# A change to a kernel

A Trainium2 kernel in raw Bass. Each change is traced through the code before it is run; then its result is given, and at the end why.

## The inputs

From the reference program:

~~~python
kernel_name = 'mk_xattn_ffn_d1_seqx_r8_e41e6f'
_drawn_inputs = setup_inputs
def setup_inputs(seed: int=0):
    np.random.seed(seed)
    _w = jnp.asarray
    def _rec_inputs():
        import jax
        import jax.numpy as jnp
        _rk = jax.random.key(seed)
        x = 7.22e-05 + 1 * jax.random.normal(jax.random.fold_in(_rk, 1), (32, 64, 256), jnp.float32)
        _lenS = 64 - jax.random.randint(jax.random.fold_in(_rk, 7), (32,), 0, max(1, 64 // 4) + 1, jnp.int32)
        _lenS2 = 64 - jax.random.randint(jax.random.fold_in(_rk, 8), (32,), 0, max(1, 64 // 4) + 1, jnp.int32)
        _ctx_2048P = jax.random.normal(jax.random.fold_in(_rk, 11), (32, 16, 256), jnp.float32)
        _ctx_2048c = jax.random.dirichlet(jax.random.fold_in(_rk, 511), 0.3 * jnp.ones((16,), jnp.float32), (32, 64))
        _ctx_2048t = jnp.einsum('bsk,bkd->bsd', _ctx_2048c, _ctx_2048P)
        _ctx_2048t = _ctx_2048t * jax.lax.rsqrt(jnp.mean(jnp.square(_ctx_2048t)) + 1e-12) * 0.953939
        ctx_2048 = 4.13588e-05 + 0.999923 * (_ctx_2048t + 0.3 * jax.random.normal(jax.random.fold_in(_rk, 611), (32, 64, 256), jnp.float32))
        return (x, ctx_2048)
    x, ctx_2048 = _rec_inputs()
    def _L0_xattn_setup():
        import jax, jax.numpy as jnp
        import numpy as np
        N_HEAD = 8
        key = jax.random.key(seed)
        k1, k2, k3 = jax.random.split(key, 3)
        b, d, m = (4, 128, 256)
        c, n = (128, 256)
        q = jax.random.normal(k1, (b, d, m), dtype=jnp.float32)
        k = jax.random.normal(k2, (d // d * b, d, n), dtype=jnp.float32).reshape(b, d, n)
        v = jax.random.normal(k3, (b, c, n), dtype=jnp.float32)
        return {'q': q, 'k': k, 'v': v}
    _L0_xattn_all = _L0_xattn_setup()
    _L0_xattn_in = {k: v for k, v in _L0_xattn_all.items() if k in ()}
    del _L0_xattn_all
    def _L0_ffn_setup():
        import jax, jax.numpy as jnp
        import numpy as np
        NUM_EXPERTS = 8
        TOP_K = 2
        EMB = 256
        MLP = 512
        B, S = (4, 128)
        key = jax.random.key(seed)
        ks = jax.random.split(key, 5)
        scale_x = 1.0
        return {'x': jax.random.normal(ks[0], (B, S, EMB), dtype=jnp.float32), 'gate_kernel': jax.random.normal(ks[1], (EMB, NUM_EXPERTS), dtype=jnp.float32) / np.sqrt(EMB), 'w0_kernel': jax.random.normal(ks[2], (NUM_EXPERTS, EMB, MLP), dtype=jnp.float32) / np.sqrt(EMB), 'w1_kernel': jax.random.normal(ks[3], (NUM_EXPERTS, EMB, MLP), dtype=jnp.float32) / np.sqrt(EMB), 'wo_kernel': jax.random.normal(ks[4], (NUM_EXPERTS, MLP, EMB), dtype=jnp.float32) / np.sqrt(MLP)}
    _L0_ffn_all = _L0_ffn_setup()
    _L0_ffn_in = {k: v for k, v in _L0_ffn_all.items() if k in ('gate_kernel', 'w0_kernel', 'w1_kernel', 'wo_kernel')}
    del _L0_ffn_all
    return {'x': x, 'ctx_2048': ctx_2048, 'L0_ffn_gate_kernel': _L0_ffn_in['gate_kernel'], 'L0_ffn_w0_kernel': _L0_ffn_in['w0_kernel'], 'L0_ffn_w1_kernel': _L0_ffn_in['w1_kernel'], 'L0_ffn_wo_kernel': _L0_ffn_in['wo_kernel']}
def setup_inputs(seed=0):
    import zlib
    import numpy as np
    out = dict(_drawn_inputs(seed))
    spreads = {}
    factors = {}
    for name, (base, spread) in spreads.items():
        noise = np.random.default_rng([zlib.crc32(name.encode()), seed]).standard_normal(out[name].shape)
        drawn = base * np.exp(spread * noise) if base else spread * noise
        out[name] = jnp.asarray(drawn.astype(out[name].dtype))
    for name, factor in factors.items():
        out[name] = (out[name] * factor).astype(out[name].dtype)
    return out
~~~

## The kernel

This version passes the check below. Parts that the changes do not touch are left out, as marked.

~~~python
import concourse.bass as bass
from concourse import mybir
from contextlib import ExitStack
def xattn_ffn_kernel(nc, x, ctx_in, gate_w, w0, w1, wo, out):
    f32 = mybir.dt.float32
    f16 = mybir.dt.float16
    bf16 = mybir.dt.bfloat16
    i32 = mybir.dt.int32
    u32 = mybir.dt.uint32
    ALU = mybir.AluOpType
    ACT = mybir.ActivationFunctionType
    AX = mybir.AxisListType
    P = 128
    B, S, M = x.shape
    HD = 8
    T = B * S // P
    ST = T // 2
# ... lines 18 to 35 left out
    E, _, F = w0.shape
    TOPK = 2
# ... lines 38 to 40 left out
    GRAIN = TAILS[-1]
    PER = P // GRAIN
    NT = ((B * S * TOPK + E * (GRAIN - 1)) // GRAIN + PER - 1) // PER
    NMIX = (E * (PER - 1) + PER - 1) // PER
    NTL = NT + NMIX
    NQ = NMIX * PER + NT - NMIX
    EVERY = 4
    AFTER = EVERY * NMIX
    ROUND = 2 ** 12 - P
    GX = 4
    PAY = 2
    WSCALE = 2.0 ** 12
    W_LOADS = 3 * E
    UNITS = ST + 1
# ... lines 55 to 67 stand in the diff
    for g in range(V_EARLY):
        slots["v", g] = len(slots)
    for p in range(PAIRS):
        slots["k", p] = len(slots)
        slots["q", p] = len(slots)
    for i in range(-LEAD, STEPS):
        t, p = i // PAIRS, i % PAIRS
        if i >= 0:
            slots["exp", i, 0] = len(slots)
            slots["exp", i, 1] = len(slots)
        if p == TURN and 0 <= t + 1 < T:
# ... lines 79 to 81 left out
        if (t, p) in rows_at:
            slots["rows", rows_at[t, p]] = len(slots)
        if (t, p) in logits_at:
            slots["logits", logits_at[t, p]] = len(slots)
    for n in range(ST - 1, UNITS):
# ... lines 87 to 89 left out
    with ctx:
        def sb(name, shape, dt=f32):
            return ctx.enter_context(nc.sbuf_tensor(name, shape, dt))
        def sem(name):
            return ctx.enter_context(nc.semaphore(name))
# ... lines 95 to 98 left out
        q_img = nc.dram_tensor("q_img", [3, IMG, PAIRS * 2 * M], f16).ap()
# ... lines 100 to 116 left out
        ident = sb("ident", [P, P])
        identh = sb("identh", [P, P], f16)
# ... lines 119 to 127 left out
        qpart = sb("qpart", [P, QPARTS, 2, M], f16)
        kpart = sb("kpart", [P, KPARTS, 2, M], bf16)
        Q = [sb(f"Q{i}", [P, PAIRS, 2, M], f16) for i in range(3)]
# ... lines 131 to 133 left out
        mp = sb("mp", [P, 2, 2, 2, MXP, PAIRS], f16)
        mrow = sb("mrow", [2 * MXP * PAIRS, 2, M], f16)
# ... lines 136 to 141 left out
        xn = sb("xn", [P, 2, M])
        zero = sb("zero", [1, M])
        mone = sb("mone", [P, T])
        tri = sb("tri", [P, P], f16)
        ones = sb("ones", [P, P], f16)
        iota_e = sb("iota_e", [P, E])
        iota_s = sb("iota_s", [P, P], f16)
        iota_t = sb("iota_t", [P, NTL], f16)
        iota_q = sb("iota_q", [P, NQ], f16)
        masks = sb("masks", [P, KINDS, E], i32)
        token1 = sb("token1", [P, T], f16)
        absent = sb("absent", [P, 2, NT], f16)
        spare = sb("spare", [P, 2, NT], f16)
        spare_own = sb("spare_own", [P, NT], f16)
        spare_any = sb("spare_any", [NT, 1], f16)
        spare_diag = sb("spare_diag", [NT, NT], f16)
# ... lines 158 to 161 left out
        first = pt.rearrange("p s u m -> p (s u m)").bitcast(f16)
# ... lines 163 to 170 left out
        chosen = sb("chosen", [P, TOPK, T])
# ... lines 172 to 174 left out
        wts = sb("wts", [P, TOPK, T])
        pay = sb("pay", [P, PAY, TOPK, T], f16)
        counts = res.rearrange("p u m -> p (u m)").rearrange("p (a t e) -> p a t e", a=4, t=T)
        A, before_t = counts[:, 0:TOPK], counts[:, 3]
        cnt = counts[:, 2].rearrange("p t e -> p (t e)").bitcast(f16)[:, 0:T * E].rearrange("p (t e) -> p t e", e=E)
        last = [a.rearrange("p j u m -> p (j u m)").bitcast(f32).rearrange("p (a u m) -> p a u m", a=n, u=2)
                for a, n in ((K[2][:, 2:PAIRS], 3), (Q[2][:, 0:6], 3))]
        x2_last, inv_last, normed_last = ([last[i // 2][:, a, i % 2, :] for i in range(4)] for a in range(3))
        unperm = sb("unperm", [P, 2, P])
        stats3 = sb("stats3", [P, 4, 6])
        mv3 = sb("mv3", [P, 4, 2])
        veps3 = sb("veps3", [P, 4])
        rstd3 = sb("rstd3", [P, 4])
# ... lines 188 to 195 stand in the diff
        ends = sb("ends", [P, KINDS, E])
        firsts = sb("firsts", [P, KINDS - 1, E])
        moves = sb("moves", [P, len(TAILS), E])
        mixed_i = sb("mixed_i", [P, 2], i32)
        mixed_end = sb("mixed_end", [P, 1])
        slot = sb("slot", [P, TOPK, T])
        slot_i = sb("slot_i", [P, 2, TOPK, T], i32)
        slot_f = sb("slot_f", [P, 2, TOPK, T])
        flat_num = num.rearrange("p u m -> p (u m)")
        over = flat_num[:, 0:len(TAILS) * T * E].rearrange("p (a t e) -> p a t e", t=T, e=E)
        place = flat_num[:, len(TAILS) * T * E:(len(TAILS) + 1) * T * E].rearrange("p (t e) -> p t e", e=E)
        picked = rb.rearrange("p u m -> p (u m)")[:, 0:TOPK * T * E].rearrange("p (k t e) -> p k t e", k=TOPK, e=E)
        work = K[1].rearrange("p j u m -> p (j u m)").bitcast(f32)
        past_mix = work[:, 0:NMIX * PER * (KINDS - 1) * E].rearrange("p (i e) -> p i e", e=(KINDS - 1) * E)
        past_full = work[:, NMIX * PER * (KINDS - 1) * E:NMIX * PER * (KINDS - 1) * E + (NT - NMIX) * E].rearrange("p (i e) -> p i e", e=E)
# ... lines 211 to 215 left out
        n_past = NMIX * PER * (KINDS - 1) * E + (NT - NMIX) * E
        columns = work[:, n_past:n_past + 9 * NTL].rearrange("p (a i) -> p a i", a=9)
        tok, empty, row_of, wlow, rtok, wslot = (columns[:, a] for a in range(6))
        tokg, spare_of, pad_of = (columns[:, a, 0:NT] for a in range(6, 9))
# ... lines 220 to 226 left out
        onehot_s = K[0].rearrange("p j u m -> p (j u m)").bitcast(f16).rearrange("p (k t s) -> p k t s", k=TOPK, t=T)
        rest = q_sb.rearrange("p t m -> p (t m)").bitcast(f16)
        n_oh = TOPK * T * NTL
        onehot_t = rest[:, 0:n_oh].rearrange("p (k t i) -> p k t i", k=TOPK, t=T)
        told = rest[:, n_oh:(1 + PAY) * n_oh].rearrange("p (c k t i) -> p c k t i", c=PAY, k=TOPK, t=T)
# ... lines 232 to 237 left out
        late_sb = xn[:, 0]
        max_ps = [ctx.enter_context(nc.psum_tensor(f"max_ps{i}", [P, 2, 2, M], f32)) for i in range(2)]
        ring_ps = [ctx.enter_context(nc.psum_tensor(f"ring_ps{i}", [P, 2, M], f32)) for i in range(EXPS)]
        pv_ps = ctx.enter_context(nc.psum_tensor("pv_ps", [P, 2, M], f32))
        y_ps = [pv_ps, ring_ps[2]]
# ... lines 243 to 312 left out
        ranks_full = sem("ranks_full")
# ... lines 314 to 317 left out
        chain = sem("chain")
        told_done = sem("told_done")
# ... lines 320 to 344 left out
        spare_turned = sem("spare_turned")
        diag_done = sem("diag_done")
# ... lines 347 to 357 left out
        def flat(a):
            return a.rearrange("p u m -> p (u m)")
        class Slots:
# ... lines 361 to 373 left out
            def has(self, d):
                return not self.peeled or 0 <= self.t + d < NT
        def first_of(s):
            return isinstance(s, int)
        def run_slots(engine, step):
# ... lines 379 to 385 left out
            rounds = (NT - GX - AFTER - 2) // EVERY
# ... lines 387 to 392 left out
            for c in range(AFTER + 2 + EVERY * rounds, NT + 1):
                step(Slots(0, c))
        @block.sync
        def _(sp):
            def store_stack(g):
                if g >= 4:
                    sp.wait_ge(qk_in[g % 3], (g - 1) // 3 * 64)
                for img, part, split in ((k_img, kpart, k_split), (q_img, qpart, q_split)):
                    sp.wait_ge(split, g + 1)
                    for h in range(2):
                        half = slice(64 * h, 64 * h + 64)
                        for a in range(QPARTS):
# ... lines 405 to 408 left out
                            else:
                                src = part[half, a:a + 1].rearrange("r o u m -> r o (u m)").broadcast_to([64, KPARTS, 2 * M])
# ... lines 411 to 453 left out
            def load_num(s):
# ... lines 455 to 461 left out
                sp.dma_start(xn[:, :, :], x_rows[s]).then_inc(num_in, 16)
# ... lines 463 to 465 left out
            def load_rb(s):
# ... lines 467 to 469 left out
                sp.dma_start(rb.rearrange("p u m -> p (u m)"),
                             rden[s][:, None, :].broadcast_to([G, HD, 2 * M])).then_inc(num_in, 16)
# ... lines 472 to 476 left out
            for k in range(3):
                for img, fill in ((k_img, kc), (q_img, kc.bitcast(f16))):
# ... lines 479 to 515 left out
            for n in range(ST - 2, UNITS):
# ... lines 517 to 519 left out
            sp.wait_ge(y_out, NT * 16)
            sp.wait_ge(late_out, NMIX * 16)
        @block.gpsimd
        def _(g):
            g.memset(mhalf[:, :], -0.5).then_inc(pool_fill, 1)
            g.memset(zero[:, :], 0.0).then_inc(zero_fill, 1)
            g.memset(ident[:, :], 0.0).then_inc(pool_fill, 1)
            g.memset(identh[:, :], 0.0).then_inc(pool_fill, 1)
            g.wait_ge(pool_fill, 3)
            for m in (ident, identh):
# ... lines 530 to 534 left out
            def split_k(s):
                k = c_sb[:, 2 * s:2 * s + 2, :]
                to = kpart0 if s == 0 else kpart
# ... lines 538 to 540 left out
                g.tensor_copy(to[:, 0], k).then_inc(k_chain, 1)
                g.wait_ge(k_chain, s * 3 + 1)
                g.tensor_tensor(res[:, :, :], k, to[:, 0], ALU.subtract).then_inc(k_chain, 1)
                g.wait_ge(k_chain, s * 3 + 2)
                g.tensor_copy(to[:, 1], res[:, :, :]).then_inc(k_chain, 1)
                g.wait_ge(k_chain, s * 3 + 3)
                g.tensor_tensor(to[:, 2], res[:, :, :], to[:, 1], ALU.subtract).then_inc(k_split, 1)
# ... lines 548 to 553 left out
            def residual_sum(s):
                g.wait_ge(num_in, (s + 1) * 96)
                g.tensor_tensor(num[:, :, :], num[:, :, :], rb[:, :, :], ALU.mult).then_inc(prod_done, 1)
# ... lines 557 to 560 left out
                g.tensor_tensor(x2, num[:, :, :], xn[:, :, :], ALU.add).then_inc(x2_done, 1)
                g.wait_ge(x2_done, s + 1)
                g.dma_start(xacc_rows[s], x2).then_inc(x2_out, 16)
            def residual_norm(s):
# ... lines 565 to 570 left out
                for u in range(2):
                    last = g.tensor_scalar(normed[:, u, :], x2[:, u, :], mv2[:, u, 0:1], rstd2[:, u:u + 1],
                                           ALU.subtract, ALU.mult)
# ... lines 574 to 595 left out
            for q in range(4):
                o = HD * SLOT_OF_Q[q]
                g.tensor_copy(perm[:, :].rearrange("r (a h x) -> r a h x", a=2, h=2)[:, :, :, o:o + HD],
                              ident[:, :].rearrange("r (h d b a) -> r b a h d", h=2, d=HD, b=4)[:, q]).then_inc(consts, 1)
            of_pair = identh[:, :].rearrange("r (h d j) -> r h j d", h=2, d=HD)
            for b in range(KPARTS + QPARTS):
                for h in range(2):
# ... lines 603 to 605 left out
                    g.tensor_copy(rows, of_pair[:, h, :, None, :].broadcast_to([P, PAIRS, n, HD])).then_inc(pick_done, 1)
# ... lines 607 to 627 left out
            g.iota(iota_q[:, NMIX * PER:], [[P, NT - NMIX]], base=P * NMIX, channel_multiplier=0,
# ... lines 629 to 631 left out
            by_j = ident[:, :].rearrange("r (j x) -> r j x", x=32)
            for q in range(4):
                o = (HD + 1) * (q % 3)
                to = slice(32 * q, 32 * q + 32)
                g.tensor_copy(unperm[:, 0, to].rearrange("r (j d) -> r j d", d=HD), by_j[:, :, o:o + HD]).then_inc(unperm_fill, 1)
                g.tensor_copy(unperm[:, 1, to].rearrange("r (j d) -> r j d", d=HD),
                              by_j[:, :, o + HD:o + HD + 1].broadcast_to([P, 4, HD])).then_inc(unperm_fill, 1)
# ... lines 639 to 667 left out
            for k, t in by_pool:
                g.tensor_scalar(onehot_s[:, k, t, :], iota_s[:, :], slot_f[:, 0, k, t:t + 1], token1f[:, t:t + 1],
                                ALU.is_equal, ALU.mult).then_inc(told_pool, 1)
            def gather(sl):
# ... lines 672 to 675 left out
                g.indirect_dma_start(gx[sl.buf], None, xrow, bass.IndirectOffsetOnAxis(ap=gidx[sl.buf][:, 0:1], axis=0)
                                     ).then_inc(gx_in[sl.buf], 16)
            def scatter(sl):
# ... lines 679 to 683 left out
                g.indirect_dma_start(xacc, bass.IndirectOffsetOnAxis(ap=sidx[sl.par][:, 0:1], axis=0), y_sb[sl.par],
                                     None, compute_op=ALU.add).then_inc(y_out, 16)
            def scatter_late(sl):
# ... lines 687 to 689 left out
                g.indirect_dma_start(xacc, bass.IndirectOffsetOnAxis(ap=late_idx[:, 0:1], axis=0), late_sb,
# ... lines 691 to 707 left out
        def _(a):
            def evac_v(g):
                ps = flat(bank(("v", g))).rearrange("p (b x) -> p b x", x=32)
# ... lines 711 to 717 left out
            def evac_stack(which, p, stack):
                a.wait_ge(ring_full, slots[which, p] + 1)
                a.activation(stack[0:IMG, p].rearrange("r u m -> r (u m)"), flat(bank((which, p)))[0:IMG, :],
                             ACT.Copy).then_inc(ring_read, 1)
            def evac_max(t):
# ... lines 723 to 726 left out
                a.activation(mrow[:, t % 2, :], bank(("max", t))[0:2 * MXP * PAIRS, 0, 0:M // 2].bitcast(f16),
                             ACT.Copy).then_inc(ring_read, 1)
            def evac_rows(m):
                w = len(unit_tiles[m]) * M
                a.wait_ge(ring_full, slots["rows", m] + 1)
                a.activation(gT.rearrange("p k t -> p (k t)")[:, 0:w], flat(bank(("rows", m)))[:, 0:w],
# ... lines 733 to 743 left out
            def evac_pv(t):
# ... lines 745 to 749 left out
                a.activation(pvs[:, :, t % 2, :], pv_ps[:, :, :], ACT.Copy).then_inc(pv_read, 1)
# ... lines 751 to 773 left out
            for i in range(STEPS):
# ... lines 775 to 783 left out
                if (t, p) in rows_at:
                    evac_rows(rows_at[t, p])
                if (t, p) in logits_at:
                    evac_logits(logits_at[t, p])
            evac_pv(T - 1)
            for m in range(ST - 1, UNITS):
                evac_rows(m)
                evac_logits(m)
            def spread_onehots():
                a.wait_ge(places_done, 1)
                for i, (k, t) in enumerate(by_act):
                    a.activation(pt[:, i // 4, i % 4 // 2, i % 2 * P:i % 2 * P + P], iota_s[:, :], ACT.Square,
                                 bias=slot_f[:, 0, k, t:t + 1], scale=-1.0).then_inc(apart, 1)
                for i, (k, t) in enumerate(by_act):
# ... lines 798 to 809 left out
            def evac_inter(sl):
# ... lines 811 to 813 left out
                a.activation(interT[sl.par], flat(ring_ps[0]), ACT.Copy).then_inc(interT_done, 1)
# ... lines 815 to 830 left out
            def experts(sl):
# ... lines 832 to 835 left out
                if sl.has(0):
# ... lines 837 to 839 left out
                    a.activation(sil[sl.par], flat(max_ps[sl.par][:, 0]), ACT.Silu).then_inc(sil_done, 1)
# ... lines 841 to 844 left out
        def _(v):
# ... lines 846 to 862 left out
            def ln1_bias(a, b, n):
                v.wait_ge(rstd_done, n)
                v.scalar_tensor_tensor(nbias[:, a:b], mv[:, a:b, 0], -1.0, rstd[:, a:b],
                                       op0=ALU.mult, op1=ALU.mult).then_inc(nbias_done, 1)
# ... lines 867 to 871 left out
            for t in range(2):
                v.tensor_scalar(q_sb[:, t, :], q_sb[:, t, :], mv[:, t, 0:1], rstd[:, t:t + 1],
                                ALU.subtract, ALU.mult).then_inc(qn_done, 1)
# ... lines 875 to 882 left out
            def reduce(n):
                t, p = n // PAIRS, n % PAIRS
                v.wait_ge(max_full, n + 1)
                v.tensor_reduce(mx[:, t % 2, :, :, p].rearrange("q mt h -> q h mt"), max_ps[n % 2][:, :, :, :],
                                axis=AX.X, op=ALU.max).then_inc(max_read, 1)
            def parts(t):
# ... lines 889 to 892 left out
                v.tensor_scalar(mp[:, b, :, :, 0, :], mx[:, b, :, :, :], -1.0 / MXSCALE, None,
                                ALU.mult).then_inc(mp_chain, 1)
                v.wait_ge(mp_chain, t + 1)
                v.scalar_tensor_tensor(mp[:, b, :, :, 1, :], mx[:, b, :, :, :], -1.0 / MXSCALE, mp[:, b, :, :, 0, :],
                                       op0=ALU.mult, op1=ALU.subtract).then_inc(mp_done, 1)
# ... lines 898 to 910 left out
            def choose(m, tiles):
# ... lines 912 to 921 left out
                v.tensor_copy(chosen[:, :, a0:a1], topi[:, a0:a1, 0:TOPK].rearrange("p u k -> p k u")).then_inc(top_done, 1)
# ... lines 923 to 925 left out
            def recip(s):
# ... lines 927 to 929 left out
                v.reciprocal(rd[:, :], den[:, :]).then_inc(rd_done, 1)
            for i in range(-LEAD, STEPS - LEAD):
# ... lines 932 to 940 left out
                elif n == PAIRS:
                    v.memset(pv_ps[:, :, :], 0.0).then_inc(pv_fill, 1)
# ... lines 943 to 949 left out
            def then(op):
                links[0] += 1
                op.then_inc(chain, 1)
                v.wait_ge(chain, links[0])
            def count(m):
                tiles = rank_sets[m]
                a, n = tiles[0], len(tiles)
                then(v.tensor_tensor(A[:, :, a:a + n], chosen[:, :, a:a + n, None].broadcast_to([P, TOPK, n, E]),
                                     iota_e[:, None, None, :].broadcast_to([P, TOPK, n, E]), ALU.is_equal))
                v.tensor_tensor(cnt[:, a:a + n], A[:, 0, a:a + n], A[:, 1, a:a + n], ALU.add).then_inc(count_done, 1)
            def ranks(m):
                tiles = rank_sets[m]
                a, n = tiles[0], len(tiles)
                to = slice(a, a + n)
                v.wait_ge(ranks_full, m + 1)
                ps = max_ps[1][:, m % 2].rearrange("p u m -> p (u m)")
                in_tile, of_tile = (ps[:, b:b + n * E].rearrange("p (t e) -> p t e", e=E) for b in (0, P))
                for j, t in enumerate(tiles):
                    then(v.tensor_tensor(before_t[:, t + 1] if t + 1 < T else total[:, :], before_t[:, t], of_tile[:, j], ALU.add))
                v.tensor_tensor(before_t[:, to], before_t[:, to], in_tile, ALU.add).then_inc(ranks_read, 1)
                v.wait_ge(ranks_read, m + 1)
            def onehots(k, tiles):
                for t in tiles:
                    v.tensor_scalar(onehot_s[:, k, t, :], iota_s[:, :], slot_f[:, 0, k, t:t + 1], token1f[:, t:t + 1],
                                    ALU.is_equal, ALU.mult).then_inc(told_done, 1)
            def residual_last(i):
                ps, x2_i, inv = max_ps[0], x2_last[i], inv_last[i]
                v.wait_ge(unperm_full, 2 * i + 1)
                then(v.reciprocal(inv, ps[:, 1, 0, :]))
                v.wait_ge(unperm_full, 2 * i + 2)
                then(v.tensor_tensor(inv, ps[:, 0, 0, :], inv, ALU.mult))
# ... lines 981 to 993 left out
            def norm_last(out, x, a, n):
                v.wait_ge(rstd3_done, n)
                for i in range(len(x)):
                    last_op = v.tensor_scalar(out[i], x[i], mv3[:, a + i, 0:1], rstd3[:, a + i:a + i + 1],
                                              ALU.subtract, ALU.mult)
                last_op.then_inc(ln3_done, 1)
            v.wait_ge(tables, 9 + KINDS)
            v.wait_ge(k_split, ST)
            then(v.memset(before_t[:, 0], 0.0))
            then(v.tensor_copy(token1f[:, :], token1[:, :]))
            then(v.tensor_scalar(minus1f[:, :], token1[:, :], -1.0, None, ALU.mult))
            residual_last(0)
            rows_stats(ST - 3)
            residual_last(1)
            stats_last(x2_last[0:2], 0)
# ... lines 1009 to 1025 stand in the diff
            grains = "p a e -> p (a e)"
            then(v.tensor_scalar(total_i[:, :], total[:, :], float(GRAIN - 1), None, ALU.add))
            then(v.tensor_tensor(len_i[:, :, :], total_i[:, None, :].broadcast_to([P, KINDS, E]), masks[:, :, :], ALU.bitwise_and))
            then(v.tensor_copy(lens[:, :, :], len_i[:, :, :]))
            v.tensor_tensor_scan(ends[:, 1:].rearrange(grains), lens[:, 1:].rearrange(grains), lens[:, 1:].rearrange(grains),
                                 0.0, op0=ALU.add, op1=ALU.max).then_inc(chain, 1)
            links[0] += 1
            then(v.tensor_tensor(over[:, 0], before_t, lens[:, 0, None, :].broadcast_to([P, T, E]), ALU.subtract))
            then(v.tensor_scalar(mixed_i[:, 0:1], ends[:, KINDS - 2, E - 1:], float(P - 1), None, ALU.add))
            then(v.tensor_scalar(mixed_i[:, 1:2], mixed_i[:, 0:1], ROUND, None, ALU.bitwise_and))
            for a in range(1, len(TAILS)):
                then(v.tensor_tensor(over[:, a], over[:, a - 1], lens[:, a, None, :].broadcast_to([P, T, E]), ALU.subtract))
# ... lines 1038 to 1040 left out
            v.tensor_tensor(place, before_t, firsts[:, 0, None, :].broadcast_to([P, T, E]), ALU.add).then_inc(chain, 1)
            links[0] += 1
            then(v.tensor_tensor(moves[:, :, :], firsts[:, 1:], ends[:, 0:KINDS - 2], ALU.subtract))
            for a in range(len(TAILS)):
                v.scalar_tensor_tensor(over[:, a], over[:, a], 0.0, moves[:, a, None, :].broadcast_to([P, T, E]),
                                       op0=ALU.is_ge, op1=ALU.mult).then_inc(chain, 1)
# ... lines 1047 to 1050 left out
            then(v.tensor_tensor(picked, A[:, :, :, :], place[:, None].broadcast_to([P, TOPK, T, E]), ALU.mult))
            then(v.tensor_reduce(slot[:, :, :], picked, axis=AX.X, op=ALU.add))
            then(v.tensor_copy(slot_i[:, 0], slot[:, :, :]))
            then(v.tensor_scalar(slot_i[:, 1], slot_i[:, 0], P - 1, None, ALU.bitwise_and))
            v.tensor_copy(slot_f[:, 0], slot_i[:, 1]).then_inc(places_done, 1)
            v.wait_ge(places_done, 1)
            then(v.tensor_tensor(slot_f[:, 1], slot[:, :, :], slot_f[:, 0], ALU.subtract))
            then(v.tensor_tensor(twice[:, :], slot_f[:, 1, 0], slot_f[:, 1, 1], ALU.is_equal))
            then(v.scalar_tensor_tensor(slot_f[:, 1, 1], twice[:, :], float(NT * P), slot_f[:, 1, 1], op0=ALU.mult, op1=ALU.add))
            v.wait_ge(x2_out, (ST - 2) * 16)
            v.wait_ge(pv_full, T * 8)
# ... lines 1062 to 1068 stand in the diff
                if not sl.mixed:
                    v.tensor_copy(gidx[c][:, :], pv_ps[:, 0, sl.col:sl.col + 1]).then_inc(gidx_done, 1)
            then(v.tensor_copy(tok[:, :], pv_ps[:, 0, 0:NTL]))
            then(v.tensor_copy(tokg[:, NMIX:], tok[:, NMIX:NT]))
            then(v.tensor_tensor(tokg[:, 0:NMIX], tok[:, 0:NMIX], tok[:, NT:], ALU.add))
            v.tensor_copy(gidx[EVERY - 1][:, :], tokg[:, 0:1]).then_inc(gidx_done, 1)
            then(v.tensor_tensor(past_mix, iota_q[:, 0:NMIX * PER, None].broadcast_to([P, NMIX * PER, (KINDS - 1) * E]),
                                 ends[:, None, 0:KINDS - 1].rearrange("p o a e -> p o (a e)").broadcast_to([P, NMIX * PER, (KINDS - 1) * E]), ALU.is_ge))
            v.tensor_reduce(expert_f[:, 0:NMIX * PER], past_mix, axis=AX.X, op=ALU.add).then_inc(chain, 1)
            links[0] += 1
            then(v.tensor_tensor(past_full, iota_q[:, NMIX * PER:, None].broadcast_to([P, NT - NMIX, E]),
                                 ends[:, None, 0].broadcast_to([P, NT - NMIX, E]), ALU.is_ge))
            then(v.tensor_reduce(expert_f[:, NMIX * PER:], past_full, axis=AX.X, op=ALU.add))
            then(v.tensor_copy(expert_i[:, :], expert_f[:, :]))
            v.tensor_scalar(expert_of[:, :], expert_i[:, :], E - 1, None, ALU.bitwise_and).then_inc(slots_done, 1)
            then(v.tensor_tensor(absent[:, :, :], onehot_t[:, 0, 0:T:T // 2, 0:NT], onehot_t[:, 1, 0:T:T // 2, 0:NT], ALU.add))
            then(v.tensor_tensor(absent[:, :, 0:NMIX], absent[:, :, 0:NMIX], onehot_t[:, 1, 0:T:T // 2, NT:NTL], ALU.add))
            then(v.scalar_tensor_tensor(spare[:, :, :], absent[:, :, :], 0.0,
                                        token1[:, 0:T:T // 2, None].broadcast_to([P, 2, NT]), op0=ALU.is_equal, op1=ALU.mult))
            v.tensor_tensor(spare_own[:, :], spare[:, 0], spare[:, 1], ALU.max).then_inc(spare_done, 1)
            v.wait_ge(e2_done, 1)
            then(v.tensor_scalar(norm[:, :], e2[:, :], 1.0, None, ALU.add))
            then(v.reciprocal(norm[:, :], norm[:, :]))
            then(v.tensor_scalar(wts[:, 0, :], norm[:, :], WSCALE, None, ALU.mult))
# ... lines 1093 to 1098 stand in the diff
                    v.tensor_tensor(told[:, c, k], onehot_t[:, k], pay[:, c, k, :, None].broadcast_to([P, T, NTL]),
                                    ALU.mult).then_inc(weights_done, 1)
            def next_gather(sl):
                if sl.has(-GX):
                    v.wait_ge(gx_in[sl.buf], (sl.turn - 1) * 16)
                v.tensor_copy(gidx[sl.buf][:, :], tokg[:, bass.ds(sl.col, 1)]).then_inc(gidx_done, 1)
            def expert_block(j, c):
                return v.value_load(expert_of[0:1, bass.ds(PER * j + c, 1)])
            def stage_w0(j, n):
                e = expert_block(j, n + 1)
                for k in range(KC):
                    v.tensor_copy(w0_st[n][:, k, :], w0_sb[:, bass.ds(e * KC + k, 1), :].rearrange("p o f -> p (o f)")
                                  ).then_inc(w0_copied, 1)
            def stage(sl):
                n = sl.c % EVERY
                if sl.peeled and sl.t == 0:
                    stage_w0(0, 0)
                if n == EVERY - 1:
                    if sl.c < AFTER - 1:
                        stage_w0(sl.j + 1, 0)
                    return
                if n + 1 < PER - 1:
                    stage_w0(sl.j, n + 1)
# ... lines 1122 to 1139 stand in the diff
                    then(v.scalar_tensor_tensor(empty[:, a:a + n], tok[:, a:a + n], 0.0, pad_of[:, 0:n],
                                                op0=ALU.is_equal, op1=ALU.mult))
                then(v.scalar_tensor_tensor(row_of[:, :], tok[:, :], -1.0, empty[:, :], op0=ALU.add, op1=ALU.add))
            def multiply(sl):
                v.wait_ge(sil_done, sl.t + 1)
                v.wait_ge(h1_full, sl.t + 1)
                if sl.has(-2):
                    v.wait_ge(inter_turned, sl.t - 1)
                v.tensor_tensor(inter[sl.par], sil[sl.par], flat(max_ps[sl.par][:, 1]), ALU.mult).then_inc(inter_done, 1)
            def experts(sl):
                if sl.has(GX):
                    next_gather(sl.at(GX))
# ... lines 1152 to 1158 stand in the diff
                    then(v.tensor_copy(wlow[:, :], y_ps[1][:, 1, NTL:2 * NTL]))
                    v.scalar_tensor_tensor(wslot[:, :], y_ps[1][:, 1, 0:NTL], 1.0, wlow[:, :], op0=ALU.mult,
                                           op1=ALU.add).then_inc(weights_read, 1)
                    v.wait_ge(weights_read, 1)
                    then(v.scalar_tensor_tensor(wslot[:, :], wslot[:, :], 1.0 / WSCALE, rtok[:, :], op0=ALU.mult, op1=ALU.mult))
                if sl.has(-1):
                    done = sl.at(-1)
                    v.wait_ge(y_full, done.t + 1)
                    if sl.has(-3):
                        v.wait_ge(y_out, (done.t - 1) * 16)
                    if done.mixed:
                        v.tensor_copy(late_idx[:, :], row_of[:, bass.ds(NT + done.j, 1)])
                        v.tensor_scalar(late_sb, y_ps[done.par][:, 0, :], wslot[:, bass.ds(NT + done.j, 1)], None,
                                        ALU.mult).then_inc(late_done, 1)
                    v.tensor_copy(sidx[done.par][:, :], row_of[:, bass.ds(done.col, 1)])
                    v.tensor_scalar(y_sb[done.par], y_ps[done.par][:, 0, :], wslot[:, bass.ds(done.col, 1)], None,
                                    ALU.mult).then_inc(y_done, 1)
                if sl.peeled and sl.t == NT - 1:
# ... lines 1177 to 1181 left out
        def _(pe):
            def scores_max(n):
# ... lines 1184 to 1191 left out
                for mt in range(2):
                    for h in range(2):
                        r = 64 * h
                        last = nc.tensor.matmul(max_ps[n % 2][:, h, mt, :],
# ... lines 1196 to 1202 left out
            def make_v(g):
# ... lines 1204 to 1207 left out
                ps = flat(bank(("v", g)))
# ... lines 1209 to 1214 left out
            def make_stack(p):
                for which, parts, b0, n in (("k", kpart0, 0, KPARTS), ("q", qpart0, KPARTS, QPARTS)):
# ... lines 1217 to 1219 left out
                    for b in range(n):
                        last = nc.tensor.matmul(flat(bank((which, p)))[0:IMG, :], lhsT=pick[:, b0 + b, p, :],
                                                rhs=parts[:, b].rearrange("p u m -> p (u m)"), start=(b == 0), stop=(b == n - 1))
                    last.then_inc(ring_full, 1)
            def turn_max(t):
                free_ring(("max", t))
                pe.wait_ge(mp_done, t + 1)
                for mt in range(2):
                    last = nc.tensor.transpose(bank(("max", t))[0:2 * MXP * PAIRS, 0, 64 * mt:64 * mt + 64].bitcast(f16),
                                               mp[:, t % 2, mt].rearrange("p h r j -> p (h r j)"), identh[:, :])
                last.then_inc(ring_full, 1)
            def turn_rows(m):
# ... lines 1232 to 1239 left out
                for u in range(n):
                    for k in range(KC):
                        last = nc.tensor.transpose(bank(("rows", m))[:, u, k * P:(k + 1) * P], rows_of[u][:, k * P:(k + 1) * P],
                                                   ident[:, :])
                last.then_inc(ring_full, 1)
            def unpermute(i):
# ... lines 1246 to 1251 left out
                for which in (1, 0):
                    for q in range(4):
                        at = slice(32 * q, 32 * q + 32)
                        last = nc.tensor.matmul(max_ps[0][at, which, 0, :], lhsT=unperm[:, which, at], rhs=pvs[:, q // 3, i % 2, :],
                                                start=True, stop=True)
                    last.then_inc(unperm_full, 1)
            def rank(m):
                tiles = rank_sets[m]
                if m == 0:
                    pe.wait_ge(max_read, STEPS)
                    pe.wait_ge(tables, 9 + KINDS)
                if m >= 2:
                    pe.wait_ge(ranks_read, m - 1)
                pe.wait_ge(count_done, m + 1)
                for b, with_ in ((0, tri), (P, ones)):
                    last = nc.tensor.matmul(max_ps[1][:, m % 2].rearrange("p u m -> p (u m)")[:, b:b + len(tiles) * E],
# ... lines 1268 to 1276 stand in the diff
                if m == 0:
                    pe.wait_ge(gate_in, 16)
                for u in range(len(unit_tiles[m])):
                    for k in range(KC):
                        last = nc.tensor.matmul(bank(("logits", m))[:, u, 0:E], lhsT=gT[:, 2 * u + k, :], rhs=gate_sb[:, k, :],
                                                start=(k == 0), stop=(k == KC - 1))
                last.then_inc(ring_full, 1)
            def scores_exp(i):
                t, p = i // PAIRS, i % PAIRS
                g, u = t // 2, t % 2
                free_ring(("exp", i, 1))
# ... lines 1288 to 1299 left out
            def pv(t, q, nt):
# ... lines 1301 to 1304 left out
                for j in range(4):
                    lhsT = vblock(t, nt, j, q)
                    rows = WINDOW[q][1] - WINDOW[q][0]
                    last = nc.tensor.matmul(pv_ps[32 * j:32 * j + rows, q // 3, :], lhsT=lhsT,
# ... lines 1309 to 1314 left out
            for i in range(-LEAD, STEPS):
# ... lines 1316 to 1337 left out
                if (t, p) in rows_at:
                    turn_rows(rows_at[t, p])
                if (t, p) in logits_at:
                    logits(logits_at[t, p])
                if (t, p) in unperm_at:
                    unpermute(unperm_at[t, p])
                if (t, p) in ranks_at:
                    rank(ranks_at[t, p])
            pv(T - 1, 3, 0)
            pv(T - 1, 3, 1)
            unpermute(3)
# ... lines 1349 to 1354 stand in the diff
            keep_warm(5)
            for k in range(TOPK):
                pe.wait_ge(rows_picked, k + 1)
                for t in range(T):
                    n = k * T + t
                    if (k, t) in by_act:
                        pe.wait_ge(told_act, by_act.index((k, t)) + 1)
# ... lines 1362 to 1368 stand in the diff
            keep_warm(3)
            def turn_spares():
                pe.wait_ge(spare_done, 1)
                nc.tensor.transpose(y_ps[1][0:NT, 0, P // 2:P].bitcast(f16), spare_own[:, :], identh[:, :]).then_inc(spare_turned, 1)
            def spread_spares():
                pe.wait_ge(diag_done, 1)
                nc.tensor.matmul(y_ps[1][:, 0, 0:NT], lhsT=ones[0:NT, :], rhs=spare_diag[:, :],
                                 start=True, stop=True).then_inc(spare_full, 1)
            def turn_x(sl):
                pe.wait_ge(gx_in[sl.buf], sl.turn * 16)
                if sl.has(-1):
                    pe.wait_ge(xT_done, sl.t)
                for k in range(KC):
                    last = nc.tensor.transpose(ring_ps[1][:, 0, k * P:(k + 1) * P], gx[sl.buf][:, k * P:(k + 1) * P],
                                               ident[:, :])
                last.then_inc(x_turned, 1)
            def turn_inter(sl):
# ... lines 1386 to 1388 left out
                for k in range(FC):
                    last = nc.tensor.transpose(flat(ring_ps[0])[:, k * P:(k + 1) * P], inter[sl.par][:, k * P:(k + 1) * P],
                                               ident[:, :])
                last.then_inc(inter_turned, 1)
            def slot_weights():
                pe.wait_ge(weights_done, TOPK * PAY)
                pe.wait_ge(spare_read, 1)
                for k in range(TOPK):
                    for t in range(T):
                        n = k * T + t
                        last = nc.tensor.matmul(y_ps[1][:, 1, 0:PAY * NTL].rearrange("p (c i) -> p c i", c=PAY),
                                                lhsT=onehot_s[:, k, t, :], rhs=told[:, :, k, t, :],
                                                start=(n == 0), stop=(n == TOPK * T - 1))
# ... lines 1402 to 1407 left out
            def hidden(sl, e, halves=(0, 1)):
# ... lines 1409 to 1414 left out
                for bank_of in halves:
                    w, w_st, full = ((w0_sb, w0_st, h0_full), (w1_sb, w1_st, h1_full))[bank_of]
                    if sl.mixed:
                        for k in range(KC):
                            for c in range(PER):
                                rows = slice(GRAIN * c, GRAIN * c + GRAIN)
                                last = nc.tensor.matmul(flat(max_ps[sl.par][rows, bank_of]),
# ... lines 1422 to 1424 left out
                    else:
                        for k in range(KC):
                            last = nc.tensor.matmul(flat(max_ps[sl.par][:, bank_of]), lhsT=xT[sl.par][:, k * P:(k + 1) * P],
                                                    rhs=weight(w, e, KC, k), start=(k == 0), stop=(k == KC - 1))
                    last.then_inc(full, 1)
            def output(sl, e):
# ... lines 1431 to 1435 left out
                if sl.mixed:
                    for half in wo_copied:
                        pe.wait_ge(half, (sl.j + 1) * (PER - 1))
                    for k in range(FC):
                        for c in range(PER):
                            rows = slice(GRAIN * c, GRAIN * c + GRAIN)
                            last = nc.tensor.matmul(y_ps[sl.par][rows, 0, :], lhsT=interT[sl.par][:, k * P:k * P + P][:, rows],
                                                    rhs=wo_st[c - 1][:, k, :] if c else weight(wo_sb, e, FC, k),
                                                    start=(k == 0), stop=(k == FC - 1))
                else:
                    for k in range(FC):
                        last = nc.tensor.matmul(y_ps[sl.par][:, 0, :], lhsT=interT[sl.par][:, k * P:(k + 1) * P],
# ... lines 1448 to 1453 stand in the diff
                e = expert(sl) if sl.has(0) else None
                e_before = expert(sl.at(-1)) if sl.has(-1) else None
                if sl.has(-1):
                    turn_inter(sl.at(-1))
                if sl.peeled and sl.t == NT - 1:
                    hidden(sl, e, (0,))
                    output(sl.at(-1), e_before)
                    hidden(sl, e, (1,))
                    return
                if sl.has(0):
                    hidden(sl, e)
# ... lines 1465 to 1473 stand in the diff
            run_slots(pe, experts)
def kernel(**inputs):
    import numpy as _np
    import concourse.bacc as _bacc
    from concourse import mybir as _mybir
    from concourse.bass_utils import run_bass_kernel_spmd as _run
    nc = _bacc.Bacc("TRN2", target_bir_lowering=False, num_devices=1)
    names = ["x", "ctx_2048", "L0_ffn_gate_kernel", "L0_ffn_w0_kernel", "L0_ffn_w1_kernel", "L0_ffn_wo_kernel"]
    arrays, args = {}, []
    for name in names:
# ... lines 1484 to 1491 left out
~~~

## The check

Each version is built for the chip and then run in the instruction-level simulator with its race detector on. The run must end, and the outputs must be finite and agree with the reference within bounds. A version can fail by a data race, a semaphore race, a deadlock, NaN or inf, wrong values, a read of memory that it has not written, or a refusal by the build. The simulator fills memory that was never written with NaN and refuses most reads of bytes that still belong to an earlier tile.

## Change 1, to the kernel above

~~~diff
--- before.py
+++ after.py
@@ -55,13 +55,13 @@
     unit_tiles = [(2 * m, 2 * m + 1) for m in range(ST - 1)] + [(T - 2,), (T - 1,)]
     rows_at = {(2 * m + 5, 6): m for m in range(ST - 3)}
     logits_at = {(2 * m + 6, 0): m for m in range(ST - 3)}
-    rows_at[T - 1, 1] = ST - 3
-    logits_at[T - 1, 2] = ST - 3
-    rows_at[T - 1, 3] = ST - 2
-    logits_at[T - 1, 4] = ST - 2
-    unperm_at = {(T - 2, 1): 0, (T - 2, 4): 1, (T - 1, 2): 2}
+    rows_at[T - 1, 2] = ST - 3
+    logits_at[T - 1, 3] = ST - 3
+    rows_at[T - 1, 4] = ST - 2
+    logits_at[T - 1, 5] = ST - 2
+    unperm_at = {(T - 2, 1): 0, (T - 2, 4): 1, (T - 1, 1): 2}
     rank_sets = (range(T - 8), range(T - 8, T - 2), range(T - 2, T))
-    ranks_at = {(T - 1, 2): 0, (T - 1, 7): 1}
+    ranks_at = {(T - 1, 6): 0}
     V_EARLY = 3
     v_at = {(2 * g - 4, 5): g for g in range(V_EARLY, ST)}
     slots = {}
@@ -188,8 +188,9 @@
         total = sb("total", [P, E])
         token1f = sb("token1f", [P, T])
         minus1f = sb("minus1f", [P, T])
-        by_act = [(k, t) for k in range(TOPK) for t in range(2, T, 4)]
-        by_pool = [(k, t) for k in range(TOPK) for t in range(3, T, 4)]
+        by_act = [(0, t) for t in (3, 7, 11, 14)] + [(1, t) for t in (2, 5, 8, 11, 14)]
+        by_pool = [(0, t) for t in (5, 10, 15)] + [(1, t) for t in (4, 9, 13)]
+        by_dve = [(k, t) for k in range(TOPK) for t in range(T) if (k, t) not in by_act + by_pool]
         total_i = sb("total_i", [P, E], i32)
         len_i = sb("len_i", [P, KINDS, E], i32)
         lens = sb("lens", [P, KINDS, E])
@@ -1009,17 +1010,17 @@
             choose(ST - 5, rank_sets[0])
             count(0)
             norm_last(normed_last[0:2], x2_last[0:2], 0, 1)
-            ranks(0)
             residual_last(2)
             stats_last(x2_last[2:3], 2)
             choose(ST - 2, rank_sets[1])
             count(1)
             norm_last(normed_last[2:3], x2_last[2:3], 2, 2)
-            ranks(1)
+            ranks(0)
             residual_last(3)
             stats_last(x2_last[3:4], 3)
             choose(ST - 1, unit_tiles[ST - 1])
             norm_last(normed_last[3:4], x2_last[3:4], 3, 3)
+            ranks(1)
             choose(ST, unit_tiles[ST])
             count(2)
             ranks(2)
@@ -1062,7 +1063,7 @@
             for k in range(TOPK):
                 v.tensor_tensor(onehot_t[:, k], slot_f[:, 1, k, :, None].broadcast_to([P, T, NTL]),
                                 iota_t[:, None, :].broadcast_to([P, T, NTL]), ALU.is_equal).then_inc(rows_picked, 1)
-                onehots(k, [t for t in range(T) if (k, t) not in by_act and (k, t) not in by_pool])
+                onehots(k, [t for n, t in by_dve if n == k])
             v.wait_ge(told_full, 1)
             for c in range(GX):
                 sl = Slots(0, c)
@@ -1093,6 +1094,10 @@
             then(v.tensor_tensor(wts[:, 1, :], wts[:, 0, :], e2[:, :], ALU.mult))
             then(v.tensor_copy(pay[:, 0], wts[:, :, :]))
             then(v.tensor_tensor(pay[:, 1], wts[:, :, :], pay[:, 0], ALU.subtract))
+            v.wait_ge(spare_turned, 1)
+            then(v.tensor_reduce(spare_any[:, :], y_ps[1][0:NT, 0, P // 2:P].bitcast(f16), axis=AX.X, op=ALU.max))
+            v.tensor_tensor(spare_diag[:, :], identh[0:NT, 0:NT], spare_any[:, 0:1].broadcast_to([NT, NT]),
+                            ALU.mult).then_inc(diag_done, 1)
             v.wait_ge(rows_picked, TOPK)
             for k in range(TOPK):
                 for c in range(PAY):
@@ -1122,18 +1127,14 @@
                 if n < PER - 1:
                     e = expert_block(sl.j, n + 1)
                     v.tensor_copy(wo_st[n][:, 0:FC // 2, :], wo_sb[:, bass.ds(e * FC, FC // 2), :]).then_inc(wo_copied[0], 1)
-            def turned_spares():
-                v.wait_ge(spare_turned, 1)
-                then(v.tensor_reduce(spare_any[:, :], y_ps[1][0:NT, 0, P // 2:P].bitcast(f16), axis=AX.X, op=ALU.max))
-                v.tensor_tensor(spare_diag[:, :], identh[0:NT, 0:NT], spare_any[:, 0:1].broadcast_to([NT, NT]),
-                                ALU.mult).then_inc(diag_done, 1)
-                then(v.tensor_scalar(rtok[:, :], tok[:, :], 1.0, None, ALU.max))
-                then(v.reciprocal(rtok[:, :], rtok[:, :]))
-            def slot_rows():
+            def spread_back():
                 v.wait_ge(spare_full, 1)
                 v.scalar_tensor_tensor(spare_of[:, :], spare_own[:, :], 0.0, y_ps[1][:, 0, 0:NT], op0=ALU.is_equal,
                                        op1=ALU.mult).then_inc(spare_read, 1)
                 v.wait_ge(spare_read, 1)
+                then(v.tensor_scalar(rtok[:, :], tok[:, :], 1.0, None, ALU.max))
+                then(v.reciprocal(rtok[:, :], rtok[:, :]))
+            def slot_rows():
                 then(v.tensor_tensor(spare_of[:, :], spare_of[:, :], spare_own[:, :], ALU.add))
                 then(v.tensor_scalar(pad_of[:, :], spare_of[:, :], 1.0, None, ALU.max))
                 for a, n in ((0, NT), (NT, NMIX)):
@@ -1152,7 +1153,7 @@
                 if sl.has(0) and not (sl.peeled and sl.t == NT - 1):
                     multiply(sl)
                 if sl.peeled and sl.t == 0:
-                    turned_spares()
+                    spread_back()
                 if sl.peeled and sl.t == 1:
                     slot_rows()
                     v.wait_ge(weights_full, 1)
@@ -1268,9 +1269,9 @@
                                             lhsT=with_[:, :], rhs=cnt[:, tiles[0]:tiles[-1] + 1].rearrange("p t e -> p (t e)"),
                                             start=True, stop=True)
                 last.then_inc(ranks_full, 1)
-            def keep_warm(n):
+            def keep_warm(n, to=max_ps[1][:, 1]):
                 for _ in range(n):
-                    nc.tensor.matmul(flat(max_ps[1][:, 1]), lhsT=ident[:, :], rhs=flat(xn), start=True, stop=True)
+                    nc.tensor.matmul(flat(to), lhsT=ident[:, :], rhs=flat(xn), start=True, stop=True)
             def logits(m):
                 free_ring(("logits", m))
                 pe.wait_ge(ring_read, slots["rows", m] + 1)
@@ -1349,6 +1350,9 @@
             for m in range(ST - 1, UNITS):
                 turn_rows(m)
                 logits(m)
+                if m < UNITS - 1:
+                    rank(1)
+                    keep_warm(2, pv_ps)
             pe.wait_ge(ring_read, slots["logits", UNITS - 1] + 1)
             rank(2)
             pe.wait_ge(ranks_read, 2)
@@ -1362,7 +1366,7 @@
                     elif (k, t) in by_pool:
                         pe.wait_ge(told_pool, by_pool.index((k, t)) + 1)
                     else:
-                        pe.wait_ge(told_done, k * T // 2 + t // 4 * 2 + t % 4 + 1)
+                        pe.wait_ge(told_done, by_dve.index((k, t)) + 1)
                     last = nc.tensor.matmul(pv_ps[:, 0, 0:NTL], lhsT=onehot_s[:, k, t, :], rhs=onehot_t[:, k, t, :],
                                             start=(n == 0), stop=(n == TOPK * T - 1))
             last.then_inc(told_full, 1)
@@ -1448,6 +1452,7 @@
                                                 rhs=weight(wo_sb, e, FC, k), start=(k == 0), stop=(k == FC - 1))
                 last.then_inc(y_full, 1)
             pe.wait_ge(slots_done, 1)
+            turn_spares()
             turn_x(Slots(0, 0))
             pe.wait_ge(w_in, W_LOADS * 16)
             def experts(sl):
@@ -1465,9 +1470,8 @@
                 if sl.has(1):
                     turn_x(sl.at(1))
                 if sl.peeled and sl.t == 0:
-                    turn_spares()
+                    spread_spares()
                 if sl.peeled and sl.t == 1:
-                    spread_spares()
                     slot_weights()
                 if sl.has(-1):
                     output(sl.at(-1), e_before)
~~~

### Trace

1. The hunks in order.
   - Schedule tables: `rows_at`/`logits_at` for units 5 and 6 move to (15,2), (15,3), (15,4), (15,5). `unperm_at` for 2 moves to (15,1). `rank(0)` moves to (15,6), and `rank(1)` leaves the loop.
   - `by_act`, `by_pool`, `by_dve`: new split of the 32 one-hots, touching `pt`, `onehot_s`, `told_act`, `told_pool`, `told_done`.
   - DVE tail: `ranks(0)` and `ranks(1)` move later.
   - `onehots` takes its list from `by_dve`.
   - The spare reduce and diagonal move ahead of the expert loop. `turned_spares` becomes `spread_back`, which also holds the `rtok` work.
   - `keep_warm` gains a target. PE runs `rank(1)` and `keep_warm(2, pv_ps)` between units 7 and 8.
   - The `told_done` wait is indexed by `by_dve`.
   - PE: `turn_spares` before `turn_x(Slots(0, 0))`, `spread_spares` at t=0, `slot_weights` at t=1.

2. Sizes: T = 32·64/128 = 16, ST = 8, UNITS = 9. Units 0 to 6 are pairs, unit 7 is tile 14, unit 8 is tile 15. Rank sets are tiles 0-7, 8-13 and 14-15.

3. Do ring slots stay consistent? `slots` is filled by walking the same `rows_at` and `logits_at`, rows before logits. PE and ACT test the same dictionaries in the same order. Unit 5 rows (15,2) precede its logits (15,3), and unit 6 follows at 4 and 5. Every reader uses `slots[...]`, so the renumbering is common to both sides.

4. Does the new PE/DVE order form a cycle? PE: unpermute(2), rows 5, logits 5, rows 6, logits 6, rank(0), end of loop, unpermute(3), rows 7, logits 7, rank(1), rows 8, logits 8, rank(2). DVE: choose to tile 7, count(0), norm_last(0:2), residual_last(2), choose(6), count(1), norm_last(2), ranks(0), residual_last(3), choose(7), norm_last(3), ranks(1), choose(8), count(2), ranks(2).
   - residual_last(2) needs unpermute(2), issued at (15,1). Rows 6 need the first norm_last, which stands before it.
   - ranks(0) needs rank(0), which needs `count_done` 1 and `max_read` 128; both are earlier on DVE.
   - Rows 7 need the tile-14 norm, before ranks(0). choose(7) needs logits 7, already issued without waiting on ranks.
   - rank(1) needs `count_done` 2, before ranks(0). Rows 8 need norm_last(3), which stands before ranks(1). rank(2) needs count(2) and `ranks_read` 1.
   No cycle appears in these lines.

5. Is unpermute(2) at (15,1) too early? It reads `pvs[:, q // 3, 0, :]`, so it needs ACT's evacuation of tile 14. That evacuation's step (775 to 783), the PE's pv placement and the wait in unpermute (1246 to 1251) are left out. The tail shows that a tile's last two pieces, `pv(T - 1, 3, 0)` and `(…, 3, 1)`, come after its eight pairs. For tile 14 they therefore fall in tile 15's opening steps, and the omitted PE work of a step precedes the unpermute. An ACT evacuation placed behind an exp that PE issues only after (15,1) would hang; no printed line shows that. This remains a residual risk.

6. Do count(1) and the delayed rank(0) collide in `cnt`? rank(0) reads f16 tiles 0-7, elements 0-63. count(1) writes tiles 8-13, elements 64-111. The bytes are disjoint. rank(1)'s read is behind `count_done` 2. `before_t` advances in ranks order 0, 1, 2 through `chain` and `ranks_read`, so tile 8's prefix exists before ranks(1).

7. PSUM for ranks: rank(0) and rank(2) use `max_ps[1][:, 0]`, rank(1) uses `[:, 1]`. rank(2) waits for `ranks_read` 1. The later default `keep_warm(5)` overwrites `[:, 1]` only after `pe.wait_ge(ranks_read, 2)`. The new `keep_warm(2)` would be a race there, but its target is `pv_ps`.

8. Is `pv_ps` free at that point? Its last earlier reader is ACT's `evac_pv(T - 1)`. ACT runs it before `evac_rows(7)`. PE's `logits(7)` waits `ring_read` for rows 7 + 1, which counts ACT's later evacuation. By the Trainium skill's page on PSUM, the ScalarE queue is strict FIFO, and an engine-attached increment fires at completion. The bank is therefore released. The DVE memset of `pv_ps` is in the opening steps. The next writer is the told matmul, on PE, with start at n=0. The width is 2·256 fp32, one 2 KiB bank. `flat(pv_ps)` takes a handle as `flat(ring_ps[0])` does.

9. Is `xn` stable when those two matmuls read it? `load_num(s)` writes both halves. If the last x rows also pass through `xn` (981 to 993 left out), tile 14's residual must wait for that pair load, and PE is past `turn_rows(7)`, which needs tile 14's norm. The visible overwrite `late_sb = xn[:, 0]` comes after DVE's told reads, thus after `told_full`. No unordered write shows.

10. One-hot split. k=0: ACT {3,7,11,14}, Pool {5,10,15}, DVE nine others. k=1: ACT {2,5,8,11,14}, Pool {4,9,13}, DVE eight others. Totals are 9 + 6 + 17 = 32 without overlap. `by_dve` is k-major with t ascending, the same as the order of `onehots(0)` and `onehots(1)`. First (0,0) waits 1; (1,0) has index 9 and waits 10, the first after nine; last (1,15) waits 17. ACT and Pool lists are also in issue order. The old formula's 8 per k is gone, so the unequal share is counted properly.

11. ACT's ninth entry, i=8, writes `pt[:, 2, 0, 0:128]`; eight entries used only slots 0 and 1. The allocation of `pt` is left out. pv works over four j blocks at a time, which suggests more than two slots. Aliases of `pt` that are filled by gathers start after `told_full`, hence after all `told_act`. An alias written earlier cannot be excluded from the page.

12. Spares. DVE increments `slots_done`, then computes `spare_own` and increments `spare_done`; after the weights it waits `spare_turned`. PE waits for `slots_done`, then `spare_done`, then transposes, with no dependence on DVE's later work. The target, `y_ps[1]` = `ring_ps[2]`, was released before `rank(2)` by the wait on the last logits `ring_read`, and `keep_warm(3)` goes to `max_ps[1]`. The f16 view is 64 fp32 columns, 128 f16. The transpose has unit step, even length and a start on an fp32 column, hence on a 4-byte boundary, so pairs fill aligned words, as the Trainium skill's PSUM page requires.

13. DVE reduces that area, then writes `spare_diag` with `diag_done`. PE at t=0 runs hidden(0), turn_x(1), then `spread_spares` behind `diag_done`, so its write to the same bank follows the read. DVE at t=0 runs `multiply`, then `spread_back` behind `spare_full`; of PE's work at t=0 `multiply` needs only hidden(0), issued earlier, and it also waits for ACT's Silu of it (`sil_done`). `spare_read` then admits `slot_weights` at t=1, whose start clears the bank's bits after the spread result was consumed. `output` at t=1 writes `y_ps[0]`; `y_ps[1]` output comes later, behind the weight handling.

14. `rtok` is still computed before t=1's `wslot`; `tok` has long been written. `slot_rows` loses the `spare_full` and `spare_read` waits, but DVE performed both at t=0. `spare_of` is written before its use. DVE at t=1 waits `weights_full`, and PE needs hidden(1), then `slot_weights` with `weights_done` 4, all available. This closes.

15. No certain fault is found. The riskiest new access is the warm-up write to `pv_ps`, closed by `pe.wait_ge(ring_read, slots["rows", m] + 1)` in `logits`. What remains open is the unseen placement of tile 14's evacuation against (15,1), and `pt` slot 2. The forecast is a pass.

Verdict before the run: it passes the check (chance of passing: 80 in 100).

### Result

The version passed the check. It also gave the right result on a Trainium2 chip.

## Why change 1 passed

A near version failed with a data race:

~~~text
PsumBankConflict: PSUM bank conflict (core 0): DVE READ(max_ps1) and the earlier PE WRITE(max_ps1) both use PSUM bank 3, partitions 0-31, and nothing orders them: the earlier instruction is PE instruction #1738 and engine DVE is only synchronized with PE instructions through #1736.
Prior Instruction I-6439 :  PE Matmult out=[dt.float32@max_ps1_set+512:[[1024, 128], [1, 512]]] in=[dt.float32@xn_set:[[512, 128], [1, 512]], dt.float32@ident_set:[[128, 128], [1, 128]]] start_tensor_calc=True stop_tensor_calc=True tile_size=(128, 128) tile_position=(0, 0) 
[cut]
~~~

From that version to this one:

~~~diff
--- before.py
+++ after.py
@@ -1270,7 +1270,7 @@
                                             start=True, stop=True)
                 last.then_inc(ranks_full, 1)
-            def keep_warm(n):
+            def keep_warm(n, to=max_ps[1][:, 1]):
                 for _ in range(n):
-                    nc.tensor.matmul(flat(max_ps[1][:, 1]), lhsT=ident[:, :], rhs=flat(xn), start=True, stop=True)
+                    nc.tensor.matmul(flat(to), lhsT=ident[:, :], rhs=flat(xn), start=True, stop=True)
             def logits(m):
                 free_ring(("logits", m))
@@ -1353,5 +1353,5 @@
                 if m < UNITS - 1:
                     rank(1)
-                    keep_warm(2)
+                    keep_warm(2, pv_ps)
             pe.wait_ge(ring_read, slots["logits", UNITS - 1] + 1)
             rank(2)
~~~

The place most likely to break is the warm-up traffic right behind `rank(1)`. `rank(1)` writes `max_ps[1][:, 1]` and signals `ranks_full`; DVE's `ranks(1)` then reads that bank. PE waits for nothing before it issues the next two matmuls.

In the near version those were `keep_warm(2)` into `max_ps[1][:, 1]`. The message names this pair: a PE write to `max_ps1_set+512` with `ident` and `xn` as operands, and a DVE read of `max_ps1`, both in bank 3. DVE was synchronized with PE only through #1736, likely the `rank(1)` matmul that signals; the write is #1738, likely the second warm-up matmul.

`keep_warm(2, pv_ps)` moves the writes to another bank. The last earlier reader of that bank is ACT's `evac_pv(T - 1)`, which precedes `evac_rows(7)`. `logits(7)` has already waited with `pe.wait_ge(ring_read, slots["rows", m] + 1)`, so the evacuation is complete. The next writers are the told matmuls, also on PE, and DVE reads only after `told_full`. The later `keep_warm(5)` may keep its default target because `pe.wait_ge(ranks_read, 2)` stands before it.

The deciding rule comes from the message and the Trainium skill's PSUM page: two engines must be ordered on one bank and quadrant.

The trace in hindsight. The forecast was right. Steps 7 and 8 decided it: step 7 said that `keep_warm(2)` on the default target "would be a race there", which the near version's run shows, and step 8 named the `ring_read` wait that frees `pv_ps`. The recounts hold: 9 + 6 + 17 = 32 one-hots, waits 1, 10 and 17, and `max_ps[1][:, 1]` for `rank(1)`. Steps 5, 9 and 11 rested on left-out lines: tile 14's evacuation, the last loads into `xn`, and the size and aliases of `pt`. The pass settles these for the simulator, and the chip gave the right result as well.

To carry over. When filler matmuls are placed directly after a matmul whose result another engine reads, check that their target bank is not the one still to be read, and find the wait that frees the bank they do write.
